# A change to a kernel

A Trainium2 kernel in Tile. Each change is traced through the code before it is run; then its result is given, and at the end why.

## The inputs

From the reference program:

~~~python
kernel_name = 'mk_xattn_seq_d4_seqx_r4_2b202d'
~~~

The reference program's inputs, by name, type and shape:

~~~text
x: float32 [4, 1024, 256]
ctx_1024: float32 [4, 77, 256]
fside_Bx16xSxS2_0: float32 [4, 16, 1024, 77]
mask_Bx16xSxS2_bk0: bool [4, 16, 1024, 77]
L0_xattn_w_qkv: float32 [256, 768]
L0_xattn_b_qkv: float32 [768]
L0_xattn_w_ckv: float32 [256, 512]
L0_xattn_b_ckv: float32 [512]
L0_xattn_g1: float32 [256]
L0_xattn_be1: float32 [256]
L0_xattn_g2: float32 [256]
L0_xattn_be2: float32 [256]
L0_xattn_gf: float32 [256]
L0_xattn_bf: float32 [256]
L0_xattn_w1: float32 [256, 1024]
L0_xattn_b1: float32 [1024]
L0_xattn_w2: float32 [1024, 256]
L0_xattn_b2: float32 [256]
L1_xattn_norm_w: float32 [256]
L1_xattn_Wq: float32 [256, 256]
L1_xattn_Wkv: float32 [256, 512]
L1_xattn_Wqf: float32 [16, 16]
L1_xattn_Wkf: float32 [16, 16]
L1_xattn_Wwin: float32 [256, 512]
L1_xattn_Wout: float32 [512, 256]
L2_xattn_Wq: float32 [256, 256]
L2_xattn_bq: float32 [256]
L2_xattn_Wk: float32 [256, 256]
L2_xattn_bk: float32 [256]
L2_xattn_Wv: float32 [256, 256]
L2_xattn_bv: float32 [256]
L2_xattn_Wo: float32 [256, 256]
L2_xattn_bo: float32 [256]
L2_xattn_gamma: float32 [256]
L2_xattn_beta: float32 [256]
L3_xattn_wq: float32 [256, 1024]
L3_xattn_wk: float32 [256, 1024]
L3_xattn_wv: float32 [256, 1024]
L3_xattn_wo: float32 [1024, 256]
L3_xattn_norm_w: float32 [256]
~~~

## The kernel

This version passes the check below. Parts that the changes do not touch are left out, as marked.

~~~python
from contextlib import ExitStack
import numpy as np
import concourse.bass as bass
import concourse.tile as tile
from concourse import mybir
from concourse.masks import make_identity
from concourse._compat import with_exitstack
F32 = mybir.dt.float32
U8 = mybir.dt.uint8
BF16 = mybir.dt.bfloat16
AF = mybir.ActivationFunctionType
ALU = mybir.AluOpType
AX = mybir.AxisListType
P = 128
NB, T, D, S = 4, 1024, 256, 77
H, DH, FF = 16, 16, 1024
NT = T // P
HP = 32
HH = H // 2
WIN = 64
HK = H * S
VW, VX = DH + 1, HP - DH - 1
NEG = -1.0e30
SC = 0.25
@with_exitstack
def tile_xattn_seq(ctx: ExitStack, tc: tile.TileContext, d: dict, out: bass.AP):
    nc = tc.nc
    cpool = ctx.enter_context(tc.tile_pool(name="const", bufs=1))
    wpool = ctx.enter_context(tc.tile_pool(name="weights", bufs=1))
    small = ctx.enter_context(tc.tile_pool(name="small", bufs=2))
    first = ExitStack()
    work = first.enter_context(tc.tile_pool(name="work", bufs=2))
    big = ctx.enter_context(tc.tile_pool(name="big", bufs=2, space=bass.MemoryType.PSUM))
    sm = ctx.enter_context(tc.tile_pool(name="sm", bufs=3, space=bass.MemoryType.PSUM))
    pvp = ctx.enter_context(tc.tile_pool(name="pv", bufs=1, space=bass.MemoryType.PSUM))
    put = [0.0]
    def mm(o, lhsT, rhs, start=True, stop=True, **kw):
        n = 1
        for k in rhs.shape[1:]:
            n *= k
        put[0] += n / 600.0
        nc.tensor.matmul(o, lhsT, rhs, start=start, stop=stop, **kw)
    ident = cpool.tile([P, P], F32, name="ident")
    make_identity(nc, ident)
    xs = []
    ctxT = cpool.tile([P, NB, 2, S], F32, name="ctxT")
    def load_x(b):
        xb = cpool.tile([P, NT, D], F32, name=f"x{b}")
        xs.append(xb)
        for hf in range(2):
            nc.sync.dma_start(
                out=xb[:, 4 * hf : 4 * hf + 4, :],
                in_=d["x"][b, 512 * hf : 512 * hf + 512, :].rearrange("(t p) e -> p t e", p=P),
            )
    def load_ctx(b):
        ct = small.tile([S, D], F32, name="ct", tag="sT")
        nc.sync.dma_start(out=ct, in_=d["ctx_1024"][b])
        pt = sm.tile([P, 2, S], F32, name="pt", tag="sm")
        for c in range(2):
            nc.tensor.transpose(pt[:, c, :], ct[:, c * P : (c + 1) * P], ident[:S, :S])
        nc.vector.tensor_copy(ctxT[:, b], pt)
    def load_plain(w_sb, w_dram):
        nc.sync.dma_start(out=w_sb, in_=w_dram.rearrange("(c p) n -> p c n", p=P))
    def load_padded(w_sb, w_dram):
        st = small.tile([P, 2, D], F32, name="st", tag="sT")
        load_plain(st, w_dram)
        nc.gpsimd.memset(w_sb, 0.0)
        nc.gpsimd.tensor_copy(
            w_sb.rearrange("p c (h r) -> p c h r", r=HP)[:, :, :, 0:DH],
            st.rearrange("p c (h r) -> p c h r", r=DH),
        )
    def load_cols(col, v_dram):
        nc.sync.dma_start(out=col, in_=v_dram.rearrange("(c p) -> p c", p=P))
    def load_row(t_sb, v_dram):
        nc.sync.dma_start(out=t_sb, in_=v_dram.partition_broadcast(t_sb.shape[0]))
# ... lines 76 to 78 left out
    def load_cols_of(*keys):
        for key, n in keys:
            cols[key] = cpool.tile([P, n], F32, name="c_" + key)
            load_cols(cols[key], d[key])
    load_cols_of(("L0_xattn_g1", 2), ("L0_xattn_be1", 2))
    nhalf = cpool.tile([P, NT], F32, name="nhalf")
    nc.gpsimd.memset(nhalf, -0.5)
    onecol = cpool.tile([P, 1], F32, name="onecol")
# ... lines 87 to 90 left out
    def plain_pair(name):
        w = wpool.tile([P, 2048], F32, name=name, tag="s1")
        return w[:, 0:1024].rearrange("p (k c n) -> p k c n", k=2, c=2)
    wqk0 = plain_pair("wqk0")
    load_plain(wqk0[:, 0], d["L0_xattn_w_qkv"][:, 0:256])
    bqk0 = cpool.tile([P, 4], F32, name="bqk0")
    load_cols(bqk0, d["L0_xattn_b_qkv"][0:512])
    load_plain(wqk0[:, 1], d["L0_xattn_w_qkv"][:, 256:512])
    s2 = wpool.tile([P, 2048], F32, name="s2", tag="s2")
# ... lines 100 to 105 left out
    bck0 = cpool.tile([P, 2], F32, name="bck0")
    load_cols(bck0, d["L0_xattn_b_ckv"][0:256])
    qks = [work.tile([P, 2, T + S], F32, name=f"qk{i}", tag=f"qk{i}", bufs=1) for i in range(3)]
    def clear(qk):
        nc.gpsimd.memset(qk, 0.0)
        nc.scalar.activation(qk[:, 1, :], qk[:, 1, :], AF.Identity, bias=onecol, scale=1.0)
    zrow = cpool.tile([4, P], F32, name="zrow")
    nc.gpsimd.memset(zrow, 0.0)
    rows = {}
    def row_tile(key, tag, v_dram, n=P):
        rows[key] = wpool.tile([P, D], F32, name="r_" + key, tag=tag)
        load_row(rows[key][:n], v_dram)
# ... lines 118 to 121 left out
    row_tile("b2", "r5", d["L0_xattn_b2"])
    ctn = work.tile([S, NB - 1, D], F32, name="ctn", tag="hT", bufs=3)
# ... lines 124 to 126 left out
    w2s = wpool.tile([P, 3, 2, D], F32, name="w2s", tag="s3")
# ... lines 128 to 132 left out
    def load3(key, pool, tag, **kw):
        l3[key] = pool.tile([P, 2 if key in ("wk", "wv") else 8, 1024 if key in ("wk", "wv") else D],
                            F32, name="l3" + key, tag=tag, **kw)
        load_plain(l3[key], d["L3_" + key])
# ... lines 137 to 140 left out
    def other_contexts():
        for b in range(1, NB):
            pt = sm.tile([P, 2, S], F32, name="pt", tag="sm")
            for c in range(2):
                nc.tensor.transpose(pt[:, c, :], ctn[:, b - 1, c * P : c * P + P], ident[:S, :S])
            nc.vector.tensor_copy(ctxT[:, b], pt)
            yield
    ffw = {}
    def load_w1():
        ffw[1] = wpool.tile([P, 2, FF], F32, name="w1", tag="s3")
        load_plain(ffw[1], d["L0_xattn_w1"])
    def load_w2():
        ffw[2] = wpool.tile([P, 8, D], F32, name="w2", tag="s4")
        load_plain(ffw[2], d["L0_xattn_w2"])
# ... lines 155 to 158 left out
    identb = cpool.tile([P, P], BF16, name="identb")
    maskd = work.tile([P, 2, P], BF16, name="maskd", tag="maskd", bufs=1)
    maskw = work.tile([P, 2, P + WIN], BF16, name="maskw", tag="maskw", bufs=1)
    maskw2 = work.tile([P, 2, P + WIN], BF16, name="maskw2", tag="maskw2", bufs=1)
    hsel = work.tile([P, HH], F32, name="hsel", tag="hsel", bufs=1)
    hsel2 = work.tile([P, 2], F32, name="hsel2", tag="hsel2", bufs=1)
    hsel4 = work.tile([P, 4], F32, name="hsel4", tag="hsel4", bufs=1)
    mrow = [work.tile([P, 4, P], F32, name=f"mrow{i}", tag=f"mrow{i}", bufs=1) for i in range(2)]
    mpart = [work.tile([P, 4, 4, 3], F32, name=f"mpart{i}", tag=f"mpart{i}", bufs=1) for i in range(2)]
    vas = [work.tile([P, NT, HH * VW + VX], F32, name=f"va{i}", tag=f"va{i}", bufs=1) for i in range(2)]
    vcs = [work.tile([S, H * VW + VX], F32, name=f"vc{i}", tag=f"vc{i}", bufs=1) for i in range(2)]
# ... lines 170 to 216 left out
    def heads_of(v):
        n = v.shape[-1] // VW * VW
        v = v[..., 0:n]
        names = "p t (h r) -> p t h r" if len(v.shape) == 3 else "p (h r) -> p h r"
        return v.rearrange(names, r=VW)[..., 0:DH]
    def inv_std(rs, mv, eps, rms):
        if rms:
            nc.gpsimd.tensor_tensor(rs, mv[:, :, 0], mv[:, :, 0], ALU.mult)
            nc.gpsimd.tensor_tensor(rs, rs, mv[:, :, 1], ALU.add)
            nc.gpsimd.tensor_scalar_add(rs, rs, eps)
        else:
            nc.gpsimd.tensor_scalar_add(rs, mv[:, :, 1], eps)
        nc.gpsimd.tensor_tensor(rs, rs, nhalf, ALU.pow)
    def stats_job(res, src_of, eps, rms):
        st = small.tile([P, NT, 6], F32, name="st6", tag="st6")
        mv = small.tile([P, NT, 2], F32, name="mv", tag="mv", bufs=3)
        rs = small.tile([P, NT], F32, name="rs", tag="rs", bufs=3)
        for t in range(NT):
            nc.vector.bn_stats(st[:, t], src_of(t))
            nc.vector.bn_aggr(mv[:, t], st[:, t])
            if t == NT - 1:
                inv_std(rs, mv, eps, rms)
                res.extend((mv, rs))
            yield
    def stats(stream, src_of, eps, rms):
        res = []
        for _ in stats_job(res, src_of, eps, rms):
            pass
        return res
    def normed(dst, src, mv, rs, t):
        if mv is None:
            nc.vector.tensor_scalar(dst, src, rs[:, t : t + 1], None, ALU.mult)
        else:
            nc.vector.tensor_scalar(
                dst, src, mv[:, t, 0:1], rs[:, t : t + 1], ALU.subtract, ALU.mult
            )
    def to_features(xT, src_of, mv, rs, g, be):
        for q in range(2):
            xn = []
            for t in range(4 * q, 4 * q + 4):
# ... lines 257 to 259 left out
                xt = small.tile([P, D], F32, name="xn", tag="xn", bufs=4)
# ... lines 261 to 264 left out
            for c in range(2):
                pt = sm.tile([P, 4, P], F32, name="ptx", tag="sm")
                for i in range(4):
                    nc.tensor.transpose(pt[:, i, :], xn[i][:, c * P : (c + 1) * P], ident)
                dst = xT[:, c, 512 * q : 512 * q + 512]
                src = pt.rearrange("p i n -> p (i n)")
                if g is None:
                    nc.vector.tensor_copy(dst, src)
                elif be is None:
                    nc.vector.tensor_scalar(dst, src, g[:, c : c + 1], None, ALU.mult)
                else:
                    nc.vector.tensor_scalar(
                        dst, src, g[:, c : c + 1], be[:, c : c + 1], ALU.mult, ALU.add
                    )
                yield None
    def project_eight(st, w, half, xT, bias):
        for q in range(2):
            pp = sm.tile([P, 512], F32, name="pp", tag="sm")
            for i in range(2):
                if i:
                    yield
                for c in range(2):
                    mm(
                        pp[:, D * i : D * i + D], w[:, c, P * half : P * half + P],
                        xT[:, c, 512 * q + D * i : 512 * q + D * i + D],
                        start=(c == 0), stop=(c == 1),
                    )
            o = st[:, 512 * q : 512 * q + 512]
            if bias is None:
                nc.scalar.copy(o, pp)
            else:
                nc.scalar.activation(o, pp, AF.Identity, bias=bias, scale=1.0)
            yield
    def spread(dst, st, g):
        for j in range(4):
            r = slice(64 * g + DH * j, 64 * g + DH * j + DH)
            nc.sync.dma_start(out=dst[HP * j : HP * j + DH], in_=st[r, :])
    def stage():
        return [
            work.tile([P, NT, P], F32, name="st8", tag="lw", bufs=4).rearrange("p t n -> p (t n)")
            for _ in range(2)
        ]
    def project_values(dst, xT, w, col0, brow):
        for q in range(4):
            pv = sm.tile([P, 2, P], F32, name="ppv", tag="sm")
            for i in range(2):
                t = 2 * q + i
                for c in range(2):
                    mm(
                        pv[:, i, :], xT[:, c, P * t : P * t + P], w[:, c, col0 : col0 + P],
                        start=(c == 0), stop=(c == 1),
                    )
            o = heads_of(dst[:, 2 * q : 2 * q + 2, :])
            i4 = pv.rearrange("p t (h r) -> p t h r", r=DH)
            if brow is None:
                nc.vector.tensor_copy(o, i4)
            else:
                bb = brow[:, col0 : col0 + P].rearrange("p (h r) -> p h r", r=DH)
                nc.vector.tensor_tensor(
# ... lines 324 to 326 left out
    def context_values(b, w, brow):
        v = vcs[b % 2]
        pv = sm.tile([S, D], F32, name="pvc", tag="sm")
        for c in range(2):
            mm(pv, ctxT[:, b, c, :], w[:, c, 0:D], start=(c == 0), stop=(c == 1))
        i3 = pv.rearrange("p (h r) -> p h r", r=DH)
        if brow is None:
            nc.vector.tensor_copy(heads_of(v), i3)
        else:
            nc.vector.tensor_tensor(
                heads_of(v), i3, brow[:S].rearrange("p (h r) -> p h r", r=DH), ALU.add
            )
        return v
    def normalise(pv, dst_of, eps):
        n = pv.shape[1]
        rec = small.tile([P, n], F32, name="rec", tag="rec", bufs=4)
        nc.vector.reciprocal(rec, pv[:, :, DH])
        nc.vector.tensor_tensor(
            dst_of, pv[:, :, 0:DH], rec.unsqueeze(2).to_broadcast([P, n, DH]), ALU.mult
        )
    later = []
    pending = []
    def defer(gaps, fn):
        later.append([gaps, fn])
    class Job:
        def __init__(self, gen, n, a=0.0, b=1.0, rest=False, us=0.0, firm=False):
            self.gen, self.n, self.a, self.b, self.did, self.rest = gen, n, a, b, 0, rest
            self.us, self.firm = us, firm or not us
        def late(self, share):
            want = self.n * min(1.0, max(0.0, (share - self.a) / (self.b - self.a)))
            return want - self.did
        def piece(self):
            self.did += 1
            return next(self.gen, StopIteration) is not StopIteration
        def run(self, share):
            while self.late(share) > 1e-6:
                if not self.piece():
                    break
        def end(self):
            self.run(1.0)
            if self.rest:
                for _ in self.gen:
                    pass
    def gap(share, jobs):
        due = [e for e in later if e[0] <= 0]
        for e in due:
            later.remove(e)
            e[1]()
        for e in later:
            e[0] -= 1
        for j in jobs:
            if j.firm:
                j.run(share)
    def fill(share, jobs, until):
        while True:
            due = [(j.late(share) * j.us, -i) for i, j in enumerate(jobs) if not j.firm and j.did < j.n]
            late, i = max(due, default=(-1.0, 0))
            if late <= 1e-6:
                break
            j = jobs[-i]
            if late < 2.0 * j.us + 1.0 and put[0] + 0.5 * j.us > until:
                break
            if not j.piece():
                j.did = j.n
    def flush():
        while pending:
            pending.pop(0)()
        while later:
            gap(0.0, ())
    def burst(parts):
        rows = [it.matmuls(p, ps) for it, p, ps in parts]
        for i in range(max(len(r) for r in rows)):
            for r in rows:
                if i < len(r):
                    for args, kw in r[i]:
                        mm(*args, skip_group_check=True, **kw)
        for it, p, ps in parts:
            it.take(p, ps)
    def pair_tile():
        return big.tile([P, 2, 512], F32, name="ps", tag="big")
# ... lines 407 to 447 left out
    def rows_of(j):
        return slice(HP * j, HP * j + HP)
    def maxima_into(qT, q0, m):
        pm = sm.tile([P, 4, P], F32, name="pm", tag="sm")
        for i in range(4):
            nc.tensor.transpose(pm[:, i, :], m[:, i, :], ident)
        qs = qT[:, q0 : q0 + 512]
        nc.vector.tensor_tensor(qs, pm.rearrange("p i n -> p (i n)"), qs, ALU.add)
    def extra_of(m):
        return m.rearrange("p i (j r) -> p i j r", r=HP)[:, :, :, DH]
    def settle(pv, dst_of, eps, then=None):
        sT = small.tile([P, 512], F32, name="sT", tag="sT")
        nc.scalar.copy(sT, pv)
        def rest():
            pt = sm.tile([P, 4, 4, HP], F32, name="pt4", tag="sm")
# ... lines 463 to 466 left out
            rec = small.tile([P, 4, 4], F32, name="rec4", tag="rec4")
# ... lines 468 to 479 left out
    class Max0:
        def __init__(self, u, segs, last):
            self.u, self.segs, self.last = u, segs, last
            self.cols = sum(k1 - k0 for _, _, k0, k1 in segs)
# ... lines 484 to 523 left out
                def into():
                    maxima_into(u["qT"], 512 * bl, m)
                    u["maxed"].add(bl)
# ... lines 527 to 533 left out
    def maxima0(u):
        return [Max0(u, segs, {4: 0, 10: 1}.get(i)) for i, segs in enumerate(MAX0)]
    class Sum0:
        def __init__(self, u, bl, kts, last):
            self.u, self.bl, self.kts, self.last = u, bl, kts, last
            self.n = S if kts[0] < 0 else P
            self.off = max(0, P * (kts[0] - 4 * bl))
            self.lo = 0 if len(kts) > 1 else self.off
            self.cols = 512 - self.lo
            self.pe = None
        def places(self):
            return ((self.kts[0], self.off, self.off, 512 - self.off),) + tuple(
                (kt, 0, 512 - P, P) for kt in self.kts[1:]
            )
        def matmuls(self, p, ps):
            u, n, rounds = self.u, self.n, []
            assert self.bl in u["maxed"]
            for kt, a, q, w in self.places():
                k0 = 0 if kt < 0 else S + P * kt
                q += 512 * self.bl
                rounds.append([
                    ((ps[:n, i, a : a + w], u["kT"][rows_of(j), k0 : k0 + n],
                      u["qT"][rows_of(j), q : q + w]), {})
                    for i, j in enumerate((2 * p, 2 * p + 1))
                ])
            return rounds
        def take(self, p, ps):
            if self.pe is None:
                self.pe = work.tile([P, 4, 512], F32, name="pe", tag="pe")
            o, n, k = self.lo, self.n, len(self.kts)
            pp = self.pe[:, 2 * p : 2 * p + 2]
            nc.scalar.activation(pp[:n, :, o:512], ps[:n, :, o:512], AF.Exp, scale=SC)
            if self.kts[0] >= 4 * self.bl:
                own = pp[:, :, o : o + k * P].rearrange("p j (k n) -> p j k n", k=k)
                nc.gpsimd.affine_select(
                    out=own, in_=own, compare_op=ALU.is_ge, fill=0.0, base=0,
                    pattern=[[0, 2], [0, k], [1, P]], channel_multiplier=-1,
                )
        def sums(self):
            u, bl, n = self.u, self.bl, self.n
            quad = u["quad"]
            if self.kts[0] < 0:
                sums_in[0] = pvp.tile([P, 512], F32, name="pv0", tag="pv")
# ... lines 577 to 587 left out
            if self.last:
                ao = small.tile([P, 4, 4, DH], F32, name="ao", tag="ao")
                x = xs[u["b"]]
                xh = x[:, 4 * bl : 4 * bl + 4, 64 * quad : 64 * quad + 64]
                def add():
                    nc.gpsimd.tensor_tensor(xh, xh, ao.rearrange("p t j r -> p t (j r)"), ALU.add)
                settle(pv, ao, None, add)
    def weights0(u):
        return [
            Sum0(u, bl, kts, kts == (4 * bl + 2,)) for bl in range(2)
            for kts in ((-1,), *((kt,) for kt in range(4 * bl + 1)), (4 * bl + 1, 4 * bl + 3), (4 * bl + 2,))
        ]
    shared = {}
    made = []
    def new_unit(b, quad):
        qk = qks[len(made) % 3]
        made.append(quad)
        nc.sync.dma_start(
            out=qk[DH::HP, 0, 0:T].rearrange("p (i n) -> p i n", n=P),
            in_=zrow.unsqueeze(1).to_broadcast([4, NT, P]),
        )
        return dict(b=b, quad=quad, qT=qk[:, 0, :], kT=qk[:, 1, :], maxed=set())
    def heads0(b, half, dst):
        def begin(quad):
            u = dst[0, b, quad] = new_unit(b, quad)
            u["va"], u["vc"] = vas[half], vcs[b % 2]
            spread(u["kT"][:, 0:S], shared["kc", b][:, half, :], quad % 2)
            return u["qT"], u["kT"][:, S:]
        sts = stage()
        to = begin(2 * half)
        xT = shared["xT0", b]
# ... lines 619 to 627 left out
    def stats0(b):
        res = shared["st0", b] = []
        yield from stats_job(res, lambda t: xs[b][:, t, :], 1e-5, False)
    def features0(b):
        xT = shared["xT0", b] = work.tile([P, 2, T], F32, name="xT0", tag="xT")
        mv, rs = shared["st0", b]
        yield from to_features(
            xT, lambda t: xs[b][:, t, :], mv, rs, cols["L0_xattn_g1"], cols["L0_xattn_be1"]
        )
    def values0(b, half):
        yield from project_values(vas[half], shared["xT0", b], wv0, P * half, rows["bv0"])
    def context0(b):
        pk = sm.tile([P, 2, S], F32, name="pk", tag="sm")
        for o in range(2):
            for c in range(2):
                mm(
                    pk[:, o, :], wck0[:, c, P * o : P * o + P], ctxT[:, b, c, :],
                    start=(c == 0), stop=(c == 1),
                )
        kc = shared["kc", b] = work.tile([P, 2, S], F32, name="kc", tag="kc", bufs=1)
# ... lines 648 to 650 left out
        yield
        context_values(b, wcv0, rows["bcv0"])
        yield
    def ffn_norms(b):
        x = xs[b]
        y = shared["y", b] = work.tile([P, NT, D], F32, name="y", tag="y", bufs=1)
        res = []
        yield from stats_job(res, lambda t: x[:, t, :], 1e-5, False)
        mv, rs = res
        for t in range(NT):
            normed(y[:, t, :], x[:, t, :], mv, rs, t)
            nc.gpsimd.tensor_tensor(y[:, t, :], y[:, t, :], rows["g2"], ALU.mult)
            nc.gpsimd.tensor_tensor(y[:, t, :], y[:, t, :], rows["be2"], ALU.add)
            yield
        res = shared["sty", b] = []
        yield from stats_job(res, lambda t: y[:, t, :], 1e-5, False)
    def ffn_features(b):
        y = shared["y", b]
        yT = shared["yT", b] = work.tile([P, 2, T], F32, name="yT", tag="xT")
        mv, rs = shared["sty", b]
        yield from to_features(
            yT, lambda t: y[:, t, :], mv, rs, cols["L0_xattn_gf"], cols["L0_xattn_bf"]
        )
    def ffn(b):
        x, yT = xs[b], shared["yT", b]
        hs = {}
        for q in range(5):
            for half in range(2):
                if q < 4:
                    h = hs[q, half] = work.tile([P, 4, D], F32, name="hT", tag="hT", bufs=3)
                    for f in range(4):
                        ph = sm.tile([P, D], F32, name="ph", tag="sm")
                        fs = slice(P * (4 * half + f), P * (4 * half + f + 1))
                        for c in range(2):
                            mm(
                                ph, ffw[1][:, c, fs], yT[:, c, D * q : D * q + D],
                                start=(c == 0), stop=(c == 1),
                            )
                        nc.vector.tensor_scalar(
                            h[:, f, :], ph,
                            cols["L0_xattn_b1"][:, 4 * half + f : 4 * half + f + 1], None, ALU.add,
                        )
                        if half and f == 3:
                            for k in range(2):
                                nc.scalar.activation(hs[q, k], hs[q, k], AF.Gelu)
                        yield
                if q and half == 0:
                    h2 = [hs.pop((q - 1, k)) for k in range(2)]
                    for i in range(2):
                        po = sm.tile([P, D], F32, name="po", tag="sm")
                        for f in range(8):
                            if f == 4:
                                yield
                                yield
                            mm(
                                po, h2[f // 4][:, f % 4, P * i : P * i + P], ffw[2][:, f, :],
                                start=(f == 0), stop=(f == 7),
                            )
                        xq = x[:, 2 * q - 2 + i, :]
                        nc.vector.tensor_tensor(xq, po, xq, ALU.add)
                        nc.gpsimd.tensor_tensor(xq, xq, rows["b2"], ALU.add)
                        yield
                        yield
    NS = NB * S
    dram = ctx.enter_context(tc.tile_pool(name="dram", bufs=1, space=bass.MemoryType.DRAM))
    kept_k = dram.tile([P, 2, 4, NS], F32, name="kept_k")
    kept_g = dram.tile([P, 2, 8, 2, NS], F32, name="kept_g")
    kept_u = [dram.tile([NB, H, S, D], F32, name=f"kept_u{i}") for i in range(2)]
    stg = wpool.tile([P, 1024], F32, name="stg", tag="s7")
    turn = [0]
    places = [stg]
    def more_places():
        places[1:] = stage()
    def place(n, size):
        turn[0] += 1
        t = places[turn[0] % len(places)]
        o = 1024 // n * (turn[0] // len(places) % n)
        return t[:, o : o + size]
    def evict(dst, src, act):
        if act:
            nc.scalar.copy(dst, src)
        else:
            nc.vector.tensor_copy(dst, src)
    def of_contexts(w, o):
        pk = sm.tile([P, NB, S], F32, name="pk", tag="sm")
        for c in range(2):
            mm(pk, w[:, c, P * o : P * o + P], ctxT[:, :, c, :], start=(c == 0), stop=(c == 1))
        return pk.rearrange("p b s -> p (b s)")
    def values2():
        vb = shared["v2"] = []
        for o in range(2):
            pk = of_contexts(l2["Wv"], o)
            v = work.tile([P, 2, NS], F32, name="v2", tag="hT", bufs=3)
            for e in range(2):
                nc.vector.tensor_scalar(
                    v[:, e, :], pk, cols["L2_xattn_bv"][:, o : o + 1], hsel2[:, e : e + 1],
                    ALU.add, ALU.mult,
                )
            vb.append(v)
            yield
    def keys2():
        for o in range(2):
            pk = of_contexts(l2["Wk"], o)
            for e in range(4):
                k = place(3, NS)
                nc.vector.tensor_scalar(
                    k, pk, cols["L2_xattn_bk"][:, o : o + 1], hsel4[:, e : e + 1],
                    ALU.add, ALU.mult,
                )
                nc.sync.dma_start(out=kept_k[:, o, e, :], in_=k)
                if e % 2:
                    yield
    def folded(dst, pairs, act):
        for heads, lhs, rhs in pairs:
            for at, lo in ((0, 0), (P, P), (NS - P, 2 * P)):
                hi = at + P
                us = place(2, 512).rearrange("p (e n) -> p e n", e=2)
                pu = [sm.tile([P, D], F32, name="pu", tag="sm") for _ in range(2)]
                for e in range(2):
                    mm(pu[e], lhs[e][:, at:hi], rhs[e], skip_group_check=True)
                for e in range(2):
                    evict(us[:, e, :], pu[e], act or e == 0)
# ... lines 773 to 781 left out
    def folded2():
        pairs = []
        for o in range(2):
            for r in (0, 2):
                for e in range(2):
                    h = HH * o + 2 * r + e
                    two = [slice(HP * (r + k), HP * (r + k) + HP) for k in range(2)]
                    pairs.append((
                        slice(h, h + 3, 2), [shared["v2"][o][q, e, :] for q in two],
                        [l2["Wo"][q, o, :] for q in two],
                    ))
        yield from folded(kept_u[0], pairs, True)
    def heads3(key):
        kv = shared[key] = [
            work.tile([P, 3, NS], F32, name="kv3", tag="hT", bufs=3) for _ in range(3)
        ]
        for f in range(8):
            evict(kv[f // 3][:, f % 3, :], of_contexts(l3[key], f), f % 2)
            yield
    def keys3():
        for f in range(8):
            for c in range(2):
                pg = [sm.tile([P, NS], F32, name="pg", tag="sm") for _ in range(2)]
# ... lines 805 to 815 left out
    def folded3():
        two = [slice(0, 64), slice(64, P)]
        yield from folded(
            kept_u[1],
            [
                (slice(2 * f, 2 * f + 2), [shared["wv"][f // 3][r, f % 3, :] for r in two],
                 [l3["wo"][r, f, :] for r in two])
                for f in range(8)
            ],
            False,
        )
    l1 = {}
    def load_wout():
        l1["wout"] = wpool.tile([P, 4, D], F32, name="wout", tag="s7")
        load_plain(l1["wout"], d["L1_xattn_Wout"])
    def feature_weights():
        wf = small.tile([DH, 2, 4, HP], F32, name="wf", tag="sT")
# ... lines 833 to 838 left out
        pf = sm.tile([P, P], F32, name="pf", tag="sm")
        wf2 = wf.rearrange("p i j r -> p i (j r)")
        mm(pf, wf2[:, 0, :], wf2[:, 1, :])
        l1["wf"] = cpool.tile([P, P], F32, name="wfd")
# ... lines 843 to 846 left out
    def load1():
        w = plain_pair("w1q")
        l1["wq"], l1["wwk"] = w[:, 0], w[:, 1]
        w = wpool.tile([P, 2048], F32, name="w1v", tag="s2")
        l1["wk"] = w[:, 0:1024].rearrange("p (c n) -> p c n", c=2)
        l1["wv"] = w[:, 1024:1536].rearrange("p (c n) -> p c n", c=2)
        l1["wwv"] = w[:, 1536:2048].rearrange("p (c n) -> p c n", c=2)
        load_padded(l1["wk"], d["L1_xattn_Wkv"][:, 0:256])
        load_plain(l1["wq"], d["L1_xattn_Wq"])
        load_plain(l1["wwk"], d["L1_xattn_Wwin"][:, 0:256])
        load_plain(l1["wv"], d["L1_xattn_Wkv"][:, 256:512])
        load_plain(l1["wwv"], d["L1_xattn_Wwin"][:, 256:512])
    class Max1:
        cols = 384
        def __init__(self, u, w):
            self.u, self.w = u, w
# ... lines 863 to 891 left out
                def into():
                    maxima_into(u["qT"], 512 * bl, m)
                    u["maxed"].add(bl)
                defer(1, into)
    def head_cols(u, key, bl):
        quad = u["quad"]
        return shared[key, u["b"], quad // 2][:, 4 * bl : 4 * bl + 4, 64 * (quad % 2) :][
            :, :, 0:64
        ].rearrange("p t (j r) -> p t j r", r=DH)
    class Lin1:
        cols = 512
        def __init__(self, u, bl):
            self.u, self.bl, self.pe = u, bl, None
        def matmuls(self, p, ps):
            u = self.u
            q = slice(512 * self.bl, 512 * self.bl + 512)
            return [[
                ((ps[:S, i, :], shared["kf", u["b"]][rows_of(j), u["quad"], :], u["qT"][rows_of(j), q]), {})
                for i, j in enumerate((2 * p, 2 * p + 1))
            ]]
        def take(self, p, ps):
            if self.pe is None:
                self.pe = work.tile([P, 4, 512], F32, name="pel", tag="pe")
            nc.scalar.activation(
                self.pe[:S, 2 * p : 2 * p + 2, :], ps[:S], AF.Square, bias=1.0, scale=0.5
            )
        def sums(self):
            u = self.u
            pv = pvp.tile([P, 512], F32, name="pvl", tag="pv")
            for j in range(4):
                mm(
                    pv[rows_of(j), :], u["vc"][:, VW * (4 * u["quad"] + j) :][:, 0:HP],
                    self.pe[:S, j, :], skip_group_check=True,
                )
            settle(pv, head_cols(u, "lin", self.bl), 1e-6)
    class Win1:
        cols = 384
        def __init__(self, u, w):
            self.u, self.w, self.pe = u, w, None
        def matmuls(self, p, ps):
            u, rounds = self.u, []
            assert {self.w // 2, min(1, (self.w + 1) // 2)} <= u["maxed"]
            for i in range(2):
                k0 = P * (2 * self.w + i)
                rounds.append([
                    ((ps[:, e, 256 * i : 256 * i + P + WIN], u["kT"][rows_of(j), k0 : k0 + P],
                      u["qT"][rows_of(j), k0 : k0 + P + WIN]), {})
                    for e, j in enumerate((2 * p, 2 * p + 1))
                ])
            return rounds
        def take(self, p, ps):
            if self.pe is None:
                self.pe = work.tile([P, 4, 2, 256], F32, name="pew", tag="pe")
# ... lines 945 to 959 left out
        def sums(self):
            u, w = self.u, self.w
            bl, quad = w // 2, u["quad"]
            if w % 2 == 0:
                sums_in[0] = pvp.tile([P, 512], F32, name="pvw", tag="pv")
            pv = sums_in[0]
            def add(kt, o, cut, first):
                for j in range(4):
                    mm(
                        pv[rows_of(j), o : o + cut.stop - cut.start],
                        u["va"][:, kt, VW * (4 * (quad % 2) + j) :][:, 0:HP],
                        self.pe[:, j, kt % 2, cut],
                        start=first, stop=False, skip_group_check=True,
                    )
# ... lines 974 to 976 left out
            if w == 1:
                keep = u["edge"] = work.tile([P, 4, WIN], F32, name="edge", tag="edge")
# ... lines 979 to 988 left out
    def weights1(u):
        if u["quad"] % 2 == 0:
            for key in ("lin", "win"):
                shared[key, u["b"], u["quad"] // 2] = work.tile(
                    [P, NT, P], F32, name=key, tag="lw", bufs=4
                )
        return [Lin1(u, 0), Win1(u, 0), Win1(u, 1), Lin1(u, 1), Win1(u, 2), Win1(u, 3)]
    def heads1(b, half, dst):
        def begin(quad):
            u = dst[1, b, quad] = new_unit(b, quad)
            u["va"], u["vc"] = vas[half], vcs[b % 2]
            return u["qT"], u["kT"]
        if b == 0:
            sts = shared["st8", 0, half]
        else:
            y = work.tile([P, NT, D], F32, name="st8", tag="y", bufs=1)
            y = y.rearrange("p t n -> p (t n)")
            sts = [y[:, T * k : T * k + T] for k in range(2)]
        to = begin(2 * half)
        xT = shared["xT1", b]
        for k, w in enumerate((l1["wq"], l1["wwk"])):
            yield from project_eight(sts[k], w, half, xT, None)
            spread(to[k][:, 0:T], sts[k], 0)
        to = begin(2 * half + 1)
        for k in range(2):
            spread(to[k][:, 0:T], sts[k], 1)
        yield
    def stats1(b):
        res = shared["st1", b] = []
        yield from stats_job(res, lambda t: xs[b][:, t, :], 1e-6, True)
    def features1(b):
        xT = shared["xT1", b] = work.tile([P, 2, T], F32, name="xT1", tag="xT")
        rs = shared["st1", b][1]
        yield from to_features(
            xT, lambda t: xs[b][:, t, :], None, rs, cols["L1_xattn_norm_w"], None
        )
    def values1(b, half):
        yield from project_values(vas[half], shared["xT1", b], l1["wwv"], P * half, None)
    def context1(b):
        pk = sm.tile([P, 4, S], F32, name="pk1", tag="sm")
        for g in range(4):
            for c in range(2):
                mm(
                    pk[:, g, :], l1["wk"][:, c, P * g : P * g + P], ctxT[:, b, c, :],
                    start=(c == 0), stop=(c == 1),
                )
        kx = work.tile([P, 4, S], F32, name="kx", tag="kx", bufs=1)
        nc.vector.tensor_copy(kx, pk)
        yield
        context_values(b, l1["wv"], None)
        yield
        pk = sm.tile([P, 4, S], F32, name="pkf", tag="sm")
        mm(pk.rearrange("p g s -> p (g s)"), l1["wf"], kx.rearrange("p g s -> p (g s)"))
        kf = work.tile([P, 4, S], F32, name="kf", tag="kf")
        nc.vector.tensor_copy(kf, pk)
        shared["kf", b] = kf
        yield
    def combine1(b, half):
        x = xs[b]
        lin, win = shared["lin", b, half], shared["win", b, half]
        for q in range(4):
            pt = sm.tile([P, 4, P], F32, name="ptc", tag="sm")
            for i in range(2):
                for k, src in enumerate((lin, win)):
                    nc.tensor.transpose(pt[:, 2 * i + k, :], src[:, 2 * q + i, :], ident)
            ct = small.tile([P, 4, P], F32, name="cT", tag="sT")
            nc.scalar.copy(ct, pt)
            yield
            yield
            po = sm.tile([P, 2, D], F32, name="po1", tag="sm")
            for i in range(2):
                if i:
                    yield
                for k in range(2):
                    mm(
                        po[:, i, :], ct[:, 2 * i + k, :], l1["wout"][:, 2 * k + half, :],
                        start=(k == 0), stop=(k == 1),
                    )
            xq = x[:, 2 * q : 2 * q + 2, :]
            nc.vector.tensor_tensor(xq, po, xq, ALU.add)
            yield
    NC = -(-HK // P)
    HSIZE = HK - P * (NC - 1)
    def rows_in(c):
        return P if c < NC - 1 else HSIZE
    def turned(s, group, pT):
        n = min(4, NC - 4 * group)
        ps = sm.tile([P, 4, P], F32, name="psT", tag="sm")
        for k in range(n):
            c = 4 * group + k
            nc.tensor.transpose(ps[:, k, :], s[:, P * c : P * c + P], ident)
        nc.scalar.copy(pT[:, 4 * group : 4 * group + n, :], ps[:, 0:n, :])
    def new_scores():
        s = late.tile([P, P * NC], F32, name="s", tag="s", bufs=3)
        nc.gpsimd.memset(s[:, HK:], 0.0)
        return s
    def load2():
        l2["Wq"] = wpool.tile([P, 2, D], F32, name="w2q", tag="s3")
        load_plain(l2["Wq"], d["L2_Wq_t"])
        row_tile("bo", "r2", d["L2_xattn_bo"])
        row_tile("gamma", "r3", d["L2_xattn_gamma"])
        row_tile("beta", "r4", d["L2_xattn_beta"])
    def load_folded(i, b):
        U = late.tile([P, NC, D], F32, name=f"U{i + 2}", tag="qu")
        rows_of_u = kept_u[i][b].rearrange("h s n -> (h s) n")
        n = P * (NC - 1)
        nc.sync.dma_start(
            out=U[:, 0 : NC - 1, :], in_=rows_of_u[0:n].rearrange("(c p) n -> p c n", p=P)
        )
        nc.sync.dma_start(out=U[0:HSIZE, NC - 1, :], in_=rows_of_u[n:HK])
        return U
    def loads2(b):
        shared["u2", b] = load_folded(0, b)
        yield
    def half_rows(e):
        return slice(64 * e, 64 * e + 64)
    def prep2(b):
        x = xs[b]
        xT = late.tile([P, 2, T], F32, name="xT2", tag="xT")
        yield from to_features(xT, lambda i: x[:, i, :], None, None, None, None)
        qT = late.tile([P, 2, T], F32, name="qT2", tag="gs")
        for o in range(2):
            for q in range(2):
                pp = sm.tile([P, 512], F32, name="pp2", tag="sm")
                for c in range(2):
                    mm(
                        pp, l2["Wq"][:, c, P * o : P * o + P], xT[:, c, 512 * q : 512 * q + 512],
                        start=(c == 0), stop=(c == 1),
                    )
                nc.scalar.activation(
                    qT[:, o, 512 * q : 512 * q + 512], pp, AF.Identity,
                    bias=cols["L2_xattn_bq"][:, o : o + 1], scale=1.0,
                )
                if o and q:
                    shared["b2", b] = qT
                yield
    def load_sides(i):
        b, t = divmod(i, NT)
        side = late.tile([P, HK + HK // 4], F32, name="side", tag="side")
        fs, mk = side[:, 0:HK], side[:, HK:].bitcast(U8)
        nc.sync.dma_start(out=fs, in_=d["fside_t"][b, P * t : P * t + P, :])
        nc.sync.dma_start(out=mk, in_=d["mask_t"][b, P * t : P * t + P, :])
        shared["side", i] = (fs, mk)
    def slot2(i, tiles, at, gap2):
# ... lines 1133 to 1164 left out
        if p3:
            U = shared["u2", p3["b"]]
            xt = xs[p3["b"]][:, p3["t"], :]
            po = pvp.tile([P, D], F32, name="po2", tag="pv")
# ... lines 1169 to 1172 left out
        if a:
            nm = a["nm"] = small.tile([P, H], F32, name="nm", tag="m16")
# ... lines 1175 to 1178 left out
        if p2:
            pT = p2["pT"] = late.tile([P, NC, P], F32, name="pT", tag="pT")
# ... lines 1181 to 1186 left out
        if p1:
            s3 = p1["s"][:, 0:HK].rearrange("p (h k) -> p h k", k=S)
            den = small.tile([P, H], F32, name="den", tag="den")
# ... lines 1190 to 1209 left out
    def stats3(b):
        res = shared["st3", b] = []
        yield from stats_job(res, lambda t: xs[b][:, t, :], 1e-6, True)
    def features3(b):
        xT = shared["xT3", b] = late.tile([P, 2, T], F32, name="xT3", tag="xT")
        rs = shared["st3", b][1]
        yield from to_features(
            xT, lambda t: xs[b][:, t, :], None, rs, cols["L3_xattn_norm_w"], None
        )
    def loads3(b):
        G = late.tile([P, 2, 8, 2, S], F32, name="G3", tag="gs")
        nc.sync.dma_start(
            out=G.rearrange("p c f e s -> p (c f e) s"),
            in_=kept_g.rearrange("p c f e (b s) -> p (c f e) b s", s=S)[:, :, b, :],
        )
        shared["b3", b] = (G.rearrange("p c f e s -> p c (f e s)"), load_folded(1, b))
        yield
    def slot3(i, tiles, at, gap2):
        a, p2 = None, tiles.get(i - 2)
        if i < NB * NT:
            b, t = divmod(i, NT)
            a = tiles[i] = dict(b=b, t=t)
            G, _ = shared["b3", b]
            xT = shared["xT3", b]
            s = a["s"] = new_scores()
            m = small.tile([P, H], F32, name="m3", tag="m16")
        if p2:
            pT = late.tile([P, NC, P], F32, name="pT", tag="pT")
# ... lines 1238 to 1259 left out
        if a:
            nc.scalar.activation(s[:, 0:HK], s[:, 0:HK], AF.Exp)
            s3 = s[:, 0:HK].rearrange("p (h k) -> p h k", k=S)
            den = small.tile([P, H], F32, name="den", tag="den")
# ... lines 1264 to 1268 left out
        if p2:
            U = shared["b3", p2["b"]][1]
            xt = xs[p2["b"]][:, p2["t"], :]
            po = pvp.tile([P, D], F32, name="po3", tag="pv")
# ... lines 1273 to 1279 left out
    def run(*gens):
        for g in gens:
            for _ in g:
                pass
    units = {}
    live = {}
    def keep(key, gen):
        if key not in live:
            live[key] = gen()
        return live[key]
    def jobs0(b, quad):
        j = []
        if quad % 2 == 0:
            a = 0.4 if (b, quad) == (0, 0) else 0.0
            j.append(Job(keep(("h0", b, quad // 2), None), 1, a, a + 0.01, True))
        if (b, quad) in ((0, 0), (0, 2), (1, 0)):
            more_places()
        if b == 0 and quad == 0:
            j.append(Job(later_constants(), 3, 0.0, 0.4))
            j.append(Job(keep("c00", None), 1, 0.1, 0.2, us=0.85))
            j.append(Job(values0(0, 0), 4, 0.2, 0.8, us=0.85))
            j.append(Job(other_contexts(), 3, 0.0, 0.1, us=0.15, firm=True))
# ... lines 1302 to 1311 left out
        if (b, quad) in ((1, 0), (1, 1)):
            j.append(Job(keep("f3", folded3), 15 - 6 * quad, 0.0, 1.0, quad == 1, us=0.85))
        if quad == 0 and b + 1 < NB:
            j.append(Job(stats0(b + 1), 8, 0.3 if b == 0 else 0.0, 1.0))
        if quad == 1:
            j.append(Job(values0(b, 1), 4, 0.15, 0.95, us=0.85))
            j.append(Job(keep(("h0", b, 1), lambda: heads0(b, 1, units)), 8, 0.0, 0.85, us=0.85))
            if b:
                j.append(Job(ffn_norms(b - 1), 24, 0.2, 1.0))
        if quad == 2:
            if b:
                j.append(Job(ffn_features(b - 1), 8, 0.0, 0.35, us=0.22, firm=True))
            if b + 1 < NB:
                j.append(Job(features0(b + 1), 8, 0.62, 1.0, us=0.22, firm=True))
            else:
                j.append(Job(stats1(0), 8, 0.0, 0.5))
                j.append(Job(features1(0), 8, 0.62, 1.0, us=0.22, firm=True))
        if quad == 3:
            if b + 1 < NB:
                j.append(Job(values0(b + 1, 0), 4, 0.15, 0.9, us=0.85))
                j.append(Job(context0(b + 1), 2, 0.0, 0.4, us=0.9, firm=True))
                j.append(Job(keep(("h0", b + 1, 0), lambda: heads0(b + 1, 0, units)), 8, 0.15, 0.85, us=0.85))
            else:
                j.append(Job(context1(0), 3, 0.3, 0.5, us=0.8, firm=True))
                j.append(Job(values1(0, 0), 4, 0.4, 0.95, us=0.85))
                j.append(Job(keep(("h1", 0, 0), lambda: heads1(0, 0, units)), 8, 0.45, 0.85, us=0.85))
        for fb, n, a, last in (
            (b - 1, 15, 0.4, 0) if quad == 2 else (b - 1, 11, 0.0, 0) if quad == 3 else
            (b - 2, 24, 0.0, 0) if quad == 0 else (b - 2, 14, 0.0, 1),
        ):
            if fb >= 0:
                j.append(Job(keep(("ffn", fb), lambda: ffn(fb)), n, a, 0.97, last, us=0.43))
        return j
    def jobs1(b, quad):
        j = []
        h = 4 * b + quad
        if h == 0:
            j.append(Job(keep(("ffn", 2), None), 24, 0.0, 1.0, us=0.43))
        if h == 1:
            j.append(Job(keep(("ffn", 2), None), 14, 0.0, 1.0, True, us=0.43))
            j.append(Job(ffn_norms(3), 24, 0.2, 1.0))
        if h == 2:
            j.append(Job(ffn_features(3), 8, 0.0, 0.5, us=0.22, firm=True))
        if 2 <= h <= 5:
            j.append(Job(keep(("ffn", 3), lambda: ffn(3)), (14, 11, 25, 14)[h - 2],
                         0.6 if h == 2 else 0.0, 1.0, h == 5, us=0.43))
        if quad % 2 == 0:
            j.append(Job(keep(("h1", b, quad // 2), None), 1, 0.0, 0.01, True))
        if quad == 1:
            j.append(Job(keep(("h1", b, 1), lambda: heads1(b, 1, units)), 8, 0.0, 0.75, us=0.85))
            j.append(Job(values1(b, 1), 4, 0.25, 0.95, us=0.85))
        if quad == 2 and b + 1 < NB:
            j.append(Job(stats1(b + 1), 8, 0.0, 0.6))
            j.append(Job(features1(b + 1), 8, 0.65, 1.0, us=0.22, firm=True))
        if quad == 3 and b + 1 < NB:
            j.append(Job(context1(b + 1), 3, 0.0, 0.3, us=0.8, firm=True))
            j.append(Job(values1(b + 1, 0), 4, 0.25, 0.9, us=0.85))
            j.append(Job(keep(("h1", b + 1, 0), lambda: heads1(b + 1, 0, units)), 8, 0.1, 0.75, us=0.85))
        cb, half, a, last = (
            (b - 1, 0, 0.0, 1), (b - 1, 1, 0.4, 0), (b - 1, 1, 0.0, 1), (b, 0, 0.4, 0)
        )[quad]
        if cb >= 0:
            j.append(Job(keep(("comb", cb, half), lambda: combine1(cb, half)), 8, a, 1.0, last, us=0.5))
        return j
    def pair_up(ms, ts):
        out, ms = [], list(ms)
        for t in ts:
            out.append((ms.pop(0) if ms and not isinstance(t, Lin1) else None, t))
        return out + [(m, None) for m in ms]
    run(stats0(0))
    first_constants()
    head_masks()
    next(keep("c00", lambda: context0(0)))
    run(features0(0))
    run4 = keep(("h0", 0, 0), lambda: heads0(0, 0, units))
    for _ in range(8):
        next(run4)
# ... lines 1389 to 1414 left out
    step(
        pair_up([], prev),
        [Job(keep(("comb", 3, 0), None), 8, 0.0, 1.0, True, us=0.5)],
    )
    flush()
    run(combine1(3, 1))
    first.close()
    late = ctx.enter_context(tc.tile_pool(name="late", bufs=2))
    kb = shared["k2"] = late.tile([P, 2, 4, NB, S], F32, name="kb", tag="kb", bufs=1)
# ... lines 1424 to 1428 left out
        tiles = {}
# ... lines 1430 to 1433 left out
            def gap2(share):
                for j in jobs:
                    j.run(share / n)
# ... lines 1437 to 1440 left out
    def jobs2(b):
        j = []
        if b + 1 < NB:
            j.append(Job(loads2(b + 1), 1, 0.4, 0.41))
            j.append(Job(prep2(b + 1), 12, 0.1, 0.95, True))
        if 0 < b < NB:
            j.append(Job(norm2(b - 1), 16, 0.45, 1.0))
        if b == NB - 1:
            j.append(Job(stats3(0), 8, 0.0, 0.3))
            j.append(Job(features3(0), 8, 0.35, 0.9))
            j.append(Job(loads3(0), 1, 0.4, 0.41))
        return j
    def jobs3(b):
        j = []
        if b == 0:
            j.append(Job(norm2(NB - 1), 16, 0.0, 1.0))
        if b + 1 < NB:
            j.append(Job(stats3(b + 1), 8, 0.0, 0.4))
            j.append(Job(features3(b + 1), 8, 0.45, 0.95))
            j.append(Job(loads3(b + 1), 1, 0.4, 0.41))
        return j
    slots(slot2, 3, jobs2)
    slots(slot3, 2, jobs3)
def kernel(**inputs):
# ... lines 1465 to 1480 left out
    d = {
        k: nc.dram_tensor(f"in_{k}", v.shape, mybir.dt.from_np(v.dtype), kind="ExternalInput").ap()
        for k, v in a.items()
    }
    out = nc.dram_tensor("out", (NB, T, D), F32, kind="ExternalOutput").ap()
# ... lines 1486 to 1490 left out
~~~

## The check

Each version is built for the chip and then run in the instruction-level simulator with its race detector on. The run must end, and the outputs must be finite and agree with the reference within bounds. A version can fail by a data race, a semaphore race, a deadlock, NaN or inf, wrong values, a read of memory that it has not written, or a refusal by the build. The simulator fills memory that was never written with NaN and refuses most reads of bytes that still belong to an earlier tile. Tile gives a tile its slot at its first write; tiles of one tag take their slots in the order in which the code first writes them, while other ready work may be reordered; a deadlock over slots is found when the kernel is built. The race detector takes semaphore waits and drains, with what follows from them, as order. Queue order serves between TensorE's matmuls and transposes, except in the row-tile case below; on another engine it does not order a compute instruction's write after an earlier compute instruction's read, whatever the distance. It also counts as data races, when nothing orders them, two engines on one PSUM bank and 32-partition quadrant, reads included; two matmuls from different row tiles of one tiling mode into one bank and quadrant; and two Pool instructions in which different Q7 cores both read or both write the same 16 partitions, the cores being counted from each operand's start partition. A wait on an engine's compute instruction covers its earlier compute instructions. Most reads of SBUF or PSUM bytes last written under another tensor's name are refused, padding included.

## Change 1, to the kernel above

~~~diff
--- before.py
+++ after.py
@@ -278,18 +278,14 @@
                     )
                 yield None
     def project_eight(st, w, half, xT, bias):
-        for q in range(2):
-            pp = sm.tile([P, 512], F32, name="pp", tag="sm")
-            for i in range(2):
-                if i:
-                    yield
-                for c in range(2):
-                    mm(
-                        pp[:, D * i : D * i + D], w[:, c, P * half : P * half + P],
-                        xT[:, c, 512 * q + D * i : 512 * q + D * i + D],
-                        start=(c == 0), stop=(c == 1),
-                    )
-            o = st[:, 512 * q : 512 * q + 512]
+        for q in range(4):
+            pp = sm.tile([P, D], F32, name="pp", tag="sm")
+            for c in range(2):
+                mm(
+                    pp, w[:, c, P * half : P * half + P], xT[:, c, D * q : D * q + D],
+                    start=(c == 0), stop=(c == 1),
+                )
+            o = st[:, D * q : D * q + D]
             if bias is None:
                 nc.scalar.copy(o, pp)
             else:
@@ -696,19 +692,18 @@
                         yield
                 if q and half == 0:
                     h2 = [hs.pop((q - 1, k)) for k in range(2)]
-                    for i in range(2):
-                        po = sm.tile([P, D], F32, name="po", tag="sm")
+                    for k in range(4):
+                        i, ns = k // 2, slice(P * (k % 2), P * (k % 2) + P)
+                        po = sm.tile([P, P], F32, name="po", tag="sm")
                         for f in range(8):
-                            if f == 4:
-                                yield
-                                yield
                             mm(
-                                po, h2[f // 4][:, f % 4, P * i : P * i + P], ffw[2][:, f, :],
+                                po, h2[f // 4][:, f % 4, P * i : P * i + P], ffw[2][:, f, ns],
                                 start=(f == 0), stop=(f == 7),
                             )
                         xq = x[:, 2 * q - 2 + i, :]
-                        nc.vector.tensor_tensor(xq, po, xq, ALU.add)
-                        nc.gpsimd.tensor_tensor(xq, xq, rows["b2"], ALU.add)
+                        nc.vector.tensor_tensor(xq[:, ns], po, xq[:, ns], ALU.add)
+                        if k % 2:
+                            nc.gpsimd.tensor_tensor(xq, xq, rows["b2"], ALU.add)
                         yield
                         yield
     NS = NB * S
@@ -1055,18 +1050,16 @@
             nc.scalar.copy(ct, pt)
             yield
             yield
-            po = sm.tile([P, 2, D], F32, name="po1", tag="sm")
             for i in range(2):
-                if i:
-                    yield
+                po = sm.tile([P, D], F32, name="po1", tag="sm")
                 for k in range(2):
                     mm(
-                        po[:, i, :], ct[:, 2 * i + k, :], l1["wout"][:, 2 * k + half, :],
+                        po, ct[:, 2 * i + k, :], l1["wout"][:, 2 * k + half, :],
                         start=(k == 0), stop=(k == 1),
                     )
-            xq = x[:, 2 * q : 2 * q + 2, :]
-            nc.vector.tensor_tensor(xq, po, xq, ALU.add)
-            yield
+                xq = x[:, 2 * q + i, :]
+                nc.vector.tensor_tensor(xq, po, xq, ALU.add)
+                yield
     NC = -(-HK // P)
     HSIZE = HK - P * (NC - 1)
     def rows_in(c):
@@ -1340,21 +1333,21 @@
             (b - 2, 24, 0.0, 0) if quad == 0 else (b - 2, 14, 0.0, 1),
         ):
             if fb >= 0:
-                j.append(Job(keep(("ffn", fb), lambda: ffn(fb)), n, a, 0.97, last, us=0.43))
+                j.append(Job(keep(("ffn", fb), lambda: ffn(fb)), n, a, 0.97, last, us=0.85))
         return j
     def jobs1(b, quad):
         j = []
         h = 4 * b + quad
         if h == 0:
-            j.append(Job(keep(("ffn", 2), None), 24, 0.0, 1.0, us=0.43))
+            j.append(Job(keep(("ffn", 2), None), 24, 0.0, 1.0, us=0.85))
         if h == 1:
-            j.append(Job(keep(("ffn", 2), None), 14, 0.0, 1.0, True, us=0.43))
+            j.append(Job(keep(("ffn", 2), None), 14, 0.0, 1.0, True, us=0.85))
             j.append(Job(ffn_norms(3), 24, 0.2, 1.0))
         if h == 2:
             j.append(Job(ffn_features(3), 8, 0.0, 0.5, us=0.22, firm=True))
         if 2 <= h <= 5:
             j.append(Job(keep(("ffn", 3), lambda: ffn(3)), (14, 11, 25, 14)[h - 2],
-                         0.6 if h == 2 else 0.0, 1.0, h == 5, us=0.43))
+                         0.6 if h == 2 else 0.0, 1.0, h == 5, us=0.85))
         if quad % 2 == 0:
             j.append(Job(keep(("h1", b, quad // 2), None), 1, 0.0, 0.01, True))
         if quad == 1:
@@ -1371,7 +1364,7 @@
             (b - 1, 0, 0.0, 1), (b - 1, 1, 0.4, 0), (b - 1, 1, 0.0, 1), (b, 0, 0.4, 0)
         )[quad]
         if cb >= 0:
-            j.append(Job(keep(("comb", cb, half), lambda: combine1(cb, half)), 8, a, 1.0, last, us=0.5))
+            j.append(Job(keep(("comb", cb, half), lambda: combine1(cb, half)), 8, a, 1.0, last, us=0.55))
         return j
     def pair_up(ms, ts):
         out, ms = [], list(ms)
~~~

### Trace

1. The diff, hunk by hunk.
 - `project_eight`: two `[P, 512]` PSUM tiles with two column groups each become four `[P, D]` tiles, tag "sm". It reads `xT[:, c, D*q : D*q+D]` and writes `st[:, D*q : D*q+D]`.
 - `ffn`: two `[P, D]` `po` tiles become four `[P, P]` tiles. The DVE add is on `xq[:, ns]`, and the Pool bias add runs when `k % 2`.
 - `combine1`: one `[P, 2, D]` `po` becomes two `[P, D]` tiles, each with its own DVE add.
 - `Job(... us=...)`: ffn goes from 0.43 to 0.85 (four places), comb from 0.5 to 0.55. No pool, bufs or semaphore line is touched.

2. Coverage in `project_eight`. D = 256. Trip q=0 takes columns 0:256, q=1 256:512, q=3 768:1024, together T = 1024. `w[:, c, P*half : P*half+P]` is unchanged, and c=0 starts while c=1 stops. The output is [128, 256] fp32 = 1 KiB, inside one 2 KiB bank. The copy or biased activation reads exactly the 256 written columns. All of `st` is written by four ScalarE writes.

3. Does the yield count of `project_eight` move anything? Before, each q gave one yield at `if i:` and one at the end, 2 x 2 = 4. After, there is one per trip, 4. `heads1` calls it twice, so 8, and its `spread` of `sts[k]` still follows the fourth yield, when all four column blocks are written. `for _ in range(8): next(run4)` therefore keeps its meaning for the call in `heads0`, whose deciding lines are left out but whose callee count is unchanged.

4. Values in `ffn`. k=0: i=0, ns=0:128; k=1: i=0, ns=128:256; k=2: i=1, ns=0:128; k=3: i=1, ns=128:256. For every k, f runs 0..7 with start at 0 and stop at 7, using `h2[f // 4][:, f % 4, P*i : P*i+P]` against `ffw[2][:, f, ns]`. That is the same product in two column halves. Does the bias land twice? `if k % 2:` adds `rows["b2"]` to the whole row block once, at k=1 and k=3, after both halves have been added. It lands once.

5. Ordering around that Pool add: DVE writes two halves of `xq`, then Pool reads and writes all 256 columns in place. These are accesses to the tile `xs[b]` through the same context, so Tile draws the two read-after-write edges and adds the waits. Pool touches only SBUF; the PSUM `po` is read by VectorE, one PSUM input, with fp32 output in SBUF. All operands are legal.

6. Yields in `ffn`. Before, each i gave two at f==4 and two at the end, so 8 per group. After, 4 x 2 = 8. With 8 per q<4 from the hidden part and 8 per q>=1 the total is 32 + 32 = 64. The constants agree: 15+11+24+14 = 64 and 14+11+25+14 = 64. The add that completes row block i still sits in piece 3 (i=0) and piece 7 (i=1) of the group; only the k=0 and k=2 column halves come earlier.

7. Can the "hT" tag, bufs=3, lock? At q=1, half=0, the third `h` is written while `hs[0,0]` and `hs[0,1]` are live. The four k trips read both and finish before half=1 asks for a slot, as `hs.pop` and the loop order show. At q=4 no new `h` is made. The slot pattern is intact.

8. `combine1`. Before: two yields, one at `if i:`, one at the end, so 4 per q. After: two yields, then one per i, again 4; 16 in all, matching the 8 + 8 of the jobs. Row block `2*q+i` receives k=0 and k=1 with `l1["wout"][:, 2*k+half, :]`, the same product. `ct` is last read at i=1 in the same piece as before, so its "sT" slot is held for the same pieces.

9. Does the "sm" tag, bufs=3, suffer? Formerly `pp`, `po` and `po1` stayed open across yields, while other jobs emitted "sm" tiles between. Now each of the three is written in full and its last reader is emitted before the yield, so its release never waits for an instruction that stands after a later "sm" tile. The slot is sized by the largest tile of the tag, unchanged at one bank. Pressure on slot order drops here.

10. PSUM bits: each new tile holds a single accumulation group that opens with start, so the bank-wide clearing of has_written that the Trainium skill's PSUM page describes cannot hit a half-finished neighbour in the tile. Two live tiles never share a bank, and TensorE against VectorE or ScalarE on a reused bank is ordered by the slot release.

11. The `us` values change which job `fill` picks, by `late * us`, and when it breaks. Can a job now run before its producer? No job with `us` becomes late before its share `a`, which is unchanged. `ffn` needs `shared["yT", b]`: at quad 2 `ffn_features` is firm over 0.0 to 0.35, and ffn starts at 0.4; at h=2 the pair is 0.5 and 0.6. `heads0` needs `shared["kc", b]`: `context0` is firm from 0.0 and heads0 starts at 0.15. `step` is left out, but a firm job's `run(share)` depends on share alone.

12. Can a job be starved past its step? `fill`'s `break` may now hold values or heads back behind ffn, since the test uses 2.7 instead of 1.86. `Job.end` runs to the share 1.0, though its call is in the left-out `step`. The catch-up does not depend on `us`.

13. Tags held by ffn across steps: yT ("xT", bufs=2) dies when ffn ends with `last` at quad 1 or h=5; the next yT is asked for at quad 2 and xT1(2) at h=6. "y" is read by `ffn_features` at h=2 and reused by `heads1(1, 0)` at h=3. The "lw" pair of comb(b-1, 0) is finished at quad 0 by `last`=1, before `weights1` needs it again. These bounds are steps, not pieces.

14. `combine1(b, 0)` starts at 0.4 of quad 3 and reads q=0,1 (bl 0) in its 8 pieces there. Larger `us` cannot make it start before 0.4, so lin and win are still settled earlier in the emission order. The settle tail itself is left out.

15. Weighing: arithmetic, yields, banks and slots close on printed lines. The riskiest new access is Pool's whole-row `nc.gpsimd.tensor_tensor(xq, xq, rows["b2"], ALU.add)` after two half-row DVE writes, closed by Tile's tracking of `xs[b]` and by `if k % 2:`. What remains is the changed interleaving through unseen `step`, where no printed line shows a cycle. The forecast is that the version passes.

Verdict before the run: it passes the check (chance of passing: 90 in 100).

### Result

The version passed the check.

## Why change 1 passed

A near version deadlocked:

~~~text
DeadlockException: Deadlock detected!
Tile ppv_10453 (needed by I-10454, InstMatmult from kernel.py::42) is waiting for a slot of tag 'sm' of pool 'sm' (bufs=3); all of that tag's slots are held by po1_10450, po_10379, pp_10447.
If the tiles on a line above must be live at the same time, raise bufs= for their tag or give some of them another tag.
  line 1484, in kernel: with tile.TileContext(nc) as tc:
~~~

From that version to this one:

~~~diff
--- before.py
+++ after.py
@@ -279,16 +279,12 @@
                 yield None
     def project_eight(st, w, half, xT, bias):
-        for q in range(2):
-            pp = sm.tile([P, 512], F32, name="pp", tag="sm")
-            for i in range(2):
-                if i:
-                    yield
-                for c in range(2):
-                    mm(
-                        pp[:, D * i : D * i + D], w[:, c, P * half : P * half + P],
-                        xT[:, c, 512 * q + D * i : 512 * q + D * i + D],
-                        start=(c == 0), stop=(c == 1),
-                    )
-            o = st[:, 512 * q : 512 * q + 512]
+        for q in range(4):
+            pp = sm.tile([P, D], F32, name="pp", tag="sm")
+            for c in range(2):
+                mm(
+                    pp, w[:, c, P * half : P * half + P], xT[:, c, D * q : D * q + D],
+                    start=(c == 0), stop=(c == 1),
+                )
+            o = st[:, D * q : D * q + D]
             if bias is None:
                 nc.scalar.copy(o, pp)
@@ -697,16 +693,17 @@
                 if q and half == 0:
                     h2 = [hs.pop((q - 1, k)) for k in range(2)]
-                    for i in range(2):
-                        po = sm.tile([P, D], F32, name="po", tag="sm")
+                    for k in range(4):
+                        i, ns = k // 2, slice(P * (k % 2), P * (k % 2) + P)
+                        po = sm.tile([P, P], F32, name="po", tag="sm")
                         for f in range(8):
-                            if f and f % 2 == 0:
-                                yield
                             mm(
-                                po, h2[f // 4][:, f % 4, P * i : P * i + P], ffw[2][:, f, :],
+                                po, h2[f // 4][:, f % 4, P * i : P * i + P], ffw[2][:, f, ns],
                                 start=(f == 0), stop=(f == 7),
                             )
                         xq = x[:, 2 * q - 2 + i, :]
-                        nc.vector.tensor_tensor(xq, po, xq, ALU.add)
-                        nc.gpsimd.tensor_tensor(xq, xq, rows["b2"], ALU.add)
+                        nc.vector.tensor_tensor(xq[:, ns], po, xq[:, ns], ALU.add)
+                        if k % 2:
+                            nc.gpsimd.tensor_tensor(xq, xq, rows["b2"], ALU.add)
+                        yield
                         yield
     NS = NB * S
@@ -1054,16 +1051,14 @@
             yield
             yield
-            po = sm.tile([P, 2, D], F32, name="po1", tag="sm")
             for i in range(2):
-                if i:
-                    yield
+                po = sm.tile([P, D], F32, name="po1", tag="sm")
                 for k in range(2):
                     mm(
-                        po[:, i, :], ct[:, 2 * i + k, :], l1["wout"][:, 2 * k + half, :],
+                        po, ct[:, 2 * i + k, :], l1["wout"][:, 2 * k + half, :],
                         start=(k == 0), stop=(k == 1),
                     )
-            xq = x[:, 2 * q : 2 * q + 2, :]
-            nc.vector.tensor_tensor(xq, po, xq, ALU.add)
-            yield
+                xq = x[:, 2 * q + i, :]
+                nc.vector.tensor_tensor(xq, po, xq, ALU.add)
+                yield
     NC = -(-HK // P)
     HSIZE = HK - P * (NC - 1)
~~~

The easiest place to break is tag "sm", `bufs=3`: jobs are generators that take turns, and many of them allocate there. The near version let the three kinds of tile that its message names stay open across a `yield` (`pk` of `keys2` also rests open at one, in both versions): `pp` at `if i:` / `yield`, `po1` at the same pair of lines, and `po` at `if f and f % 2 == 0:`, which left it open at three of its four resting points.

Its message names exactly these as holders, `po_10379`, `pp_10447` and `po1_10450`, with `ppv_10453` as the fourth request. Each holder's last reader is emitted only when its generator is resumed, later than `ppv`. Tile gives the tiles of one tag their slots in code order, and this kernel's `tc.manual_schedule()` makes each engine issue its instructions in the order written, so `ppv` waits for readers that come after it, while its matmul holds up the holders' remaining matmuls on TensorE. The slot rule comes from the stated check, not from a skill page.

In the passing version all three tiles are filled and read before any yield: `o = st[:, D * q : D * q + D]` with its copy, `nc.vector.tensor_tensor(xq[:, ns], po, xq[:, ns], ALU.add)`, and the add inside `for i in range(2)` of `combine1`. None of them is open when another job runs.

The kernel before the change also held all three across yields. Likely the job order kept them from meeting: `po` was open at two of four points, and `us` was 0.43 and 0.5 where the near version, whose diff shows no `us` line, already had 0.85 and 0.55; `step` is left out.

On a chip. No chip run of this version is shown, and a pass in the simulator leaves that open.

The trace in hindsight. Step 9 decided the case: it saw that each of the three tiles is read before its yield, so its release never depends on a later piece. It did not ask whether the older form could have filled all three slots, which the near version's message shows for a form with more yields inside `po` and the new `us` values. The recounts hold: 4 and 4 yields in `project_eight`, 8 and 8 per `ffn` group, 64 pieces in all, 16 for `combine1`, and 2.7 against 1.86 in `fill`. Steps 3, 11, 12 and 14 leaned on left-out `heads0`, `step` or `settle`; the pass settles the doubt over interleaving for the simulator only.

To carry over. When generators that share one small PSUM tag are interleaved, count how many tiles each can leave open at a `yield` and compare that sum, plus the next request, with `bufs`. Moving a tile's last reader before the yield takes it out of the sum.
